# A change to a kernel

A Trainium2 kernel in raw Bass. Each change is traced through the code before it is run; then its result is given, and at the end why.

## The inputs

From the reference program:

~~~python
kernel_name = 'mk_gnn_ffn_d2_gnn_r32_d09f75'
~~~

The reference program's inputs, by name, type and shape:

~~~text
x: float32 [3125, 256]
src: int32 [50000]
dst: int32 [50000]
edge_weight: float32 [50000]
L0_gnn_W1: float32 [256, 256]
L0_gnn_W2: float32 [256, 256]
L0_ffn_gate_w: float32 [256, 8]
L0_ffn_gate_b: float32 [8]
L0_ffn_w1: float32 [8, 256, 1024]
L0_ffn_b1: float32 [8, 1024]
L0_ffn_w2: float32 [8, 1024, 256]
L0_ffn_b2: float32 [8, 256]
L1_gnn_W1: float32 [256, 256]
L1_gnn_a1_src: float32 [4, 64]
L1_gnn_a1_dst: float32 [4, 64]
L1_gnn_b1: float32 [256]
L1_gnn_ln_g: float32 [256]
L1_gnn_ln_b: float32 [256]
L1_gnn_W2: float32 [256, 256]
L1_gnn_a2_src: float32 [1, 256]
L1_gnn_a2_dst: float32 [1, 256]
L1_gnn_b2: float32 [256]
L1_ffn_W_gat: float32 [256, 16]
L1_ffn_att_src: float32 [4, 4]
L1_ffn_att_dst: float32 [4, 4]
L1_ffn_b_gat: float32 [16]
L1_ffn_ln_gamma: float32 [16]
L1_ffn_ln_beta: float32 [16]
L1_ffn_W1: float32 [4, 256, 512]
L1_ffn_b1: float32 [4, 512]
L1_ffn_W2: float32 [4, 512, 256]
L1_ffn_b2: float32 [4, 256]
L1_ffn_edge_index: int32 [2, 32768]
~~~

## The kernel

This version passes the check below. Parts that the changes do not touch are left out, as marked.

~~~python
from contextlib import ExitStack
import concourse.bass as bass
from concourse import mybir
P = 128
D = 256
N = 3125
T = 25
NP_ = T * P
TAIL = N - (T - 1) * P
U = 5
TURNS = T // U
E0 = 50000
B = 7
NBLK = 56
EPAD = NBLK * B * P
ROWE = B * P
DEPTH = 4
AHEAD = 2
NONE = T
VIS = NBLK * T + 4
TURNS2 = NBLK * T // 2 + 1
E1 = 32768
FB = 8
FNBLK = E1 // (FB * P)
NEXP = 8
# ... lines 26 to 40 left out
I32 = mybir.dt.int32
U32 = mybir.dt.uint32
X_ = mybir.AxisListType.X
ds = bass.ds
class Steps:
    def __init__(self, eng, sem, start=0):
        self.eng, self.sem, self.at = eng, sem, start
    def __call__(self, ins):
        ins.then_inc(self.sem, 1)
        self.at = self.at + 1
        self.eng.wait_ge(self.sem, self.at)
# ... lines 52 to 58 left out
        self.nc.clear_and_free_semaphores(self.sems)
        self.nc.all_engine_barrier()
    def sb(self, name, shape, dt=F32):
        return self.ctx.enter_context(self.nc.sbuf_tensor(f"{self.name}_{name}", shape, dt))
    def sem(self, name):
        self.sems.append(self.nc.alloc_semaphore(f"{self.name}_{name}"))
        return self.sems[-1]
class Memory:
    pass
def dup(ap, k):
    p, a = ap.shape
    return ap.rearrange("p (a o) -> p a o", o=1).broadcast_to([p, a, k])
def alloc(nc, ctx, m):
    def sb(name, shape, dt=F32):
        return ctx.enter_context(nc.sbuf_tensor(name, shape, dt))
    m.X = sb("X", [P, T, D])
    m.ACCX = sb("ACC", [P, T + 1, D + GH])
    m.ACC = m.ACCX[:, 0:T, :]
    m.XN = sb("XN", [P, T, D])
    m.iota = sb("iota", [P, NP_ + P])
    m.pcol = sb("pcol", [P, 1])
    m.ident = sb("ident", [P, P])
    m.upper = sb("upper", [P, P])
    m.ones = sb("ones", [P, P])
    m.pen = sb("pen", [P, 1])
    m.own = sb("own", [P, 1])
    m.src = sb("src_t", [P, NBLK, B], U32)
    m.dw = sb("dw_t", [P, NBLK, 2, B])
    m.tiles = sb("tiles", [1, TURNS2], I32)
    m.blocks = sb("blocks", [1, TURNS2], I32)
    m.cum = sb("cum", [1, AHEAD + NBLK], I32)
    m.fsrc = sb("fsrc", [P, FB, FNBLK], U32)
    m.fdst = sb("fdst", [P, FB, FNBLK], U32)
    m.flo = sb("flo", [P, FB, FNBLK])
    m.fhi = sb("fhi", [P, FB, FNBLK])
    m.mean = sb("mean", [P, T])
    m.rstd = sb("rstd", [P, T])
    m.XT = m.XN[:].rearrange("p t d -> p (t d)").rearrange("p (k n) -> p k n", k=2)
    m.vec = sb("vec", [P, 2, D])
    m.gscale = sb("gscale", [P, T])
    m.gidx = sb("gidx", [P, T], U32)
    m.gate = sb("gate", [P, T, KEXP])
    m.EDU = sb("EDU", [P, T, 2 * GH])
    m.EDB = sb("EDB", [P, T + 1, 6 * GH], BF16)
    m.W = {k: sb(f"W_{k}", [P, 2, n]) for k, n in
           (("c1", D), ("c2", D), ("g1", D + 8), ("g2", D + 2), ("gate", 8), ("gat", 24))}
    m.ps = ctx.enter_context(nc.psum_tensor("ps", [P, 8, 512], F32))
def prepare(nc, m, A):
    with Phase(nc, "prep") as f:
        raw = f.sb("raw", [NBLK, 2, ROWE], I32)
        rawf = f.sb("rawf", [NBLK, 3, ROWE])
        fraw = f.sb("fraw", [FNBLK, 2, FB * P], I32)
        frawf = f.sb("frawf", [FNBLK, 4, FB * P])
        bi = f.sb("bi", [NBLK, 2], I32)
        bf = f.sb("bf", [NBLK, 2])
        cnt = f.sb("cnt", [NBLK, 4])
# ... lines 115 to 120 stand in the diff
        s_base = f.sem("base")
        s_vis = f.sem("vis")
        s_r16 = f.sem("r16")
        s_rd = f.sem("rd")
        att = f.sb("att", [P, 4 * D + 32])
        prod = f.sb("prod", [P, 4 * D + 32])
        s_in = f.sem("in")
        s_fill = f.sem("fill")
        s_edge = f.sem("edge")
        s_iota = f.sem("iota")
        s_v = f.sem("v")
        s_tr = f.sem("tr")
        s_cp = f.sem("cp")
        s_row = f.sem("row")
        s_zero = f.sem("zero")
        full = E0 // ROWE
        rest = E0 - full * ROWE
        zrow = 15 * P
        with nc.Block() as block:
            @block.sync
            def _(sp):
                sp.dma_start(m.W["c1"][:], A["L0_gnn_W1"].rearrange("(k p) n -> p k n", p=P)).then_inc(s_in, 16)
                sp.dma_start(m.W["c2"][:], A["L0_gnn_W2"].rearrange("(k p) n -> p k n", p=P)).then_inc(s_in, 16)
                sp.dma_start(m.W["g1"][:, :, 0:D], A["L1_gnn_W1"].rearrange("(k p) n -> p k n", p=P)).then_inc(s_in, 16)
                sp.dma_start(m.W["g2"][:, :, 0:D], A["L1_gnn_W2"].rearrange("(k p) n -> p k n", p=P)).then_inc(s_in, 16)
                sp.dma_start(m.W["gate"][:], A["L0_ffn_gate_w"].rearrange("(k p) n -> p k n", p=P)).then_inc(s_in, 16)
                sp.dma_start(m.W["gat"][:, :, 0:16], A["L1_ffn_W_gat"].rearrange("(k p) n -> p k n", p=P)).then_inc(s_in, 16)
                for k, name in enumerate(("L1_gnn_a1_src", "L1_gnn_a1_dst", "L1_gnn_a2_src", "L1_gnn_a2_dst")):
                    sp.dma_start(att[:, k * D:(k + 1) * D],
                                 A[name].rearrange("a b -> (a b)").partition_broadcast(P)).then_inc(s_in, 16)
                for k, name in enumerate(("L1_ffn_att_src", "L1_ffn_att_dst")):
                    sp.dma_start(att[:, 4 * D + 16 * k:4 * D + 16 * k + 16],
                                 A[name].rearrange("a b -> (a b)").partition_broadcast(P)).then_inc(s_in, 16)
                sp.wait_ge(s_fill, 3)
                for k, name in enumerate(("src", "dst")):
                    sp.dma_start(raw[0:full, k, :], A[name][0:full * ROWE].rearrange("(b e) -> b e", e=ROWE)).then_inc(s_edge, 16)
                    sp.dma_start(raw[full:full + 1, k, 0:rest], A[name][full * ROWE:E0].rearrange("(b e) -> b e", b=1)).then_inc(s_edge, 16)
                sp.dma_start(rawf[0:full, 2, :], A["edge_weight"][0:full * ROWE].rearrange("(b e) -> b e", e=ROWE)).then_inc(s_edge, 16)
                sp.dma_start(rawf[full:full + 1, 2, 0:rest], A["edge_weight"][full * ROWE:E0].rearrange("(b e) -> b e", b=1)).then_inc(s_edge, 16)
                for k in range(2):
                    sp.dma_start(fraw[:, k, :], A["L1_ffn_edge_index"][k].rearrange("(b e) -> b e", e=FB * P)).then_inc(s_edge, 16)
                sp.wait_ge(s_in, 12 * 16)
                sp.wait_ge(s_edge, 8 * 16)
                sp.wait_ge(s_r16, 1)
                sp.dma_start(m.drows[:, :], rows16[:]).then_inc(s_rd, 16)
                sp.wait_ge(s_rd, 16)
            @block.scalar
            def _(act):
                act.wait_ge(s_fill, 4)
                act.dma_start(m.X[:, 0:T - 1, :], A["x"][0:(T - 1) * P, :].rearrange("(t p) d -> p t d", p=P)).then_inc(s_zero, 16)
                act.dma_start(m.X[0:TAIL, T - 1, :], A["x"][(T - 1) * P:N, :]).then_inc(s_zero, 16)
                act.wait_ge(s_fill, 5)
                zero = m.XN[:, 0:15, :]
                for k in range(2):
                    act.dma_start(m.slots[k * zrow:(k + 1) * zrow, :].rearrange("(p a) d -> p a d", p=P), zero).then_inc(s_zero, 16)
                act.dma_start(m.slots[2 * zrow:2 * zrow + P, :], m.XN[:, 0, :]).then_inc(s_zero, 16)
# ... lines 177 to 184 left out
            def _(v):
# ... lines 186 to 190 left out
                step = Steps(v, s_v)
# ... lines 192 to 200 left out
                for k in range(2):
                    for name, heads, base in (("g1", 4, 0), ("g2", 1, 2 * D)):
                        w = m.W[name]
# ... lines 204 to 207 left out
                    for a in range(2):
                        w = m.W["gat"]
                        step(v.tensor_tensor(prod[:, 0:16], w[:, k, 0:16], att[:, 4 * D + 16 * a:4 * D + 16 * a + 16], ALU.mult))
                        step(v.tensor_reduce(w[:, k, 16 + 4 * a:20 + 4 * a],
                                             prod[:, 0:16].rearrange("p (h c) -> p h c", h=4), X_, ALU.add))
                v.wait_ge(s_edge, 8 * 16)
                step(v.tensor_copy(rawf[:, 0:2, :], raw[:]))
                step(v.tensor_reduce(bf[:, 0:1], rawf[:, 1, :], X_, ALU.min))
                step(v.tensor_reduce(bf[:, 1:2], rawf[:, 1, :], X_, ALU.max))
                step(v.tensor_copy(bi[:], bf[:]))
                step(v.tensor_scalar(bi[:], bi[:], 7, None, ALU.logical_shift_right))
                step(v.tensor_copy(bf[:], bi[:]))
                step(v.tensor_copy(frawf[:, 0:2, :], fraw[:]))
                step(v.tensor_scalar(fraw[:, 0, :], fraw[:, 1, :], 7, None, ALU.logical_shift_right))
                step(v.tensor_scalar(fraw[:, 1, :], fraw[:, 1, :], P - 1, None, ALU.bitwise_and))
                step(v.tensor_copy(frawf[:, 2:4, :], fraw[:]))
                v.sem_inc(s_row, 1)
                v.tensor_copy(rows16[:], rawf[:, 1, :]).then_inc(s_r16, 1)
                n = 0
                for k, out in ((0, m.src[:]), (1, m.dw[:, :, 0, :]), (2, m.dw[:, :, 1, :])):
                    n += 1
                    v.wait_ge(s_tr, n)
                    v.tensor_copy(out.rearrange("p b j -> p j b"), m.ps[:, 0, 0:B * NBLK].rearrange("p (j b) -> p j b", j=B)).then_inc(s_cp, 1)
                for k, out in enumerate((m.fsrc, m.fdst, m.fhi, m.flo)):
                    n += 1
                    v.wait_ge(s_tr, n)
                    v.tensor_copy(out[:], m.ps[:, 0, 0:FB * FNBLK].rearrange("p (j b) -> p j b", j=FB)).then_inc(s_cp, 1)
                step(v.tensor_tensor(cnt[:, 0:1], bf[:, 1:2], bf[:, 0:1], ALU.subtract))
                step(v.tensor_scalar(cnt[:, 0:1], cnt[:, 0:1], 1.0, None, ALU.add))
                v.sem_inc(s_base, 1)
                v.wait_ge(s_sum, 1)
                step(v.tensor_copy(cnt[:, 1:2], m.ps[0:NBLK, 1, 0:1]))
                v.sem_inc(s_base, 1)
                step(v.tensor_tensor(cnt[:, 2:3], cnt[:, 1:2], cnt[:, 0:1], ALU.subtract))
                step(v.tensor_tensor(cnt[:, 3:4], bf[:, 0:1], cnt[:, 2:3], ALU.subtract))
                io = m.iota[0:NBLK, 0:VIS]
                step(v.tensor_scalar(inb2[:], io, cnt[:, 1:2], None, ALU.is_lt))
                step(v.scalar_tensor_tensor(out=inb[:], in0=io, scalar=cnt[:, 2:3], in1=inb2[:], op0=ALU.is_ge, op1=ALU.mult))
                v.sem_inc(s_base, 1)
                v.wait_ge(s_sum, 2)
                v.memset(m.cum[:], 0).then_inc(s_vis, 1)
                v.wait_ge(s_vis, 1)
                step(v.tensor_copy(m.cum[:, AHEAD:AHEAD + NBLK], m.ps[0:1, 1, 0:NBLK]))
                for k in range(3):
                    v.wait_ge(s_sum, 3 + k)
                    step(v.tensor_copy(seq[:, k, 1:VIS + 1].rearrange("p (a c) -> p a c", a=3), m.ps[0:1, 2:5, 0:VIS // 3]))
                    v.sem_inc(s_vis, 1)
                tl, bl, on = seq[:, 0, 1:VIS + 1], seq[:, 1, 1:VIS + 1], seq[:, 2, 1:VIS + 1]
                step(v.tensor_tensor(tl, tl, m.iota[0:1, 0:VIS], ALU.add))
                step(v.scalar_tensor_tensor(out=tl, in0=tl, scalar=-float(NONE), in1=on, op0=ALU.add, op1=ALU.mult))
                step(v.tensor_scalar(tl, tl, float(NONE), None, ALU.add))
                step(v.scalar_tensor_tensor(out=bl, in0=bl, scalar=-float(NBLK - 1), in1=on, op0=ALU.add, op1=ALU.mult))
                step(v.tensor_scalar(bl, bl, float(NBLK - 1), None, ALU.add))
                step(v.memset(seq[:, 0, 0:1], float(NONE)))
                def pick(k, at):
                    return seq[:, k, at:at + 2 * TURNS2 - 1:2]
                step(v.scalar_tensor_tensor(out=half[:, 0, :], in0=pick(0, 1), scalar=32.0, in1=pick(0, 0), op0=ALU.mult, op1=ALU.add))
                step(v.scalar_tensor_tensor(out=half[:, 0, :], in0=pick(0, 2), scalar=1024.0, in1=half[:, 0, :], op0=ALU.mult, op1=ALU.add))
# ... lines 266 to 273 stand in the diff
                n = 0
                for k in (0, 1, 2):
                    if n:
                        pe.wait_ge(s_cp, n)
                    for j in range(B):
                        last = pe.transpose(m.ps[:, 0, j * NBLK:(j + 1) * NBLK], rawf[:, k, j * P:(j + 1) * P],
                                            m.ident[0:NBLK, 0:NBLK])
                    last.then_inc(s_tr, 1)
                    n += 1
                for k in range(4):
                    pe.wait_ge(s_cp, n)
                    for j in range(FB):
                        last = pe.transpose(m.ps[:, 0, j * FNBLK:(j + 1) * FNBLK], frawf[:, k, j * P:(j + 1) * P],
                                            m.ident[0:FNBLK, 0:FNBLK])
                    last.then_inc(s_tr, 1)
                    n += 1
                pe.wait_ge(s_base, 1)
                pe.matmul(m.ps[0:NBLK, 1, 0:1], m.upper[0:NBLK, 0:NBLK], cnt[:, 0:1], start=True, stop=True).then_inc(s_sum, 1)
                pe.wait_ge(s_base, 2)
                pe.transpose(m.ps[0:1, 1, 0:NBLK], cnt[:, 1:2], m.ident[0:NBLK, 0:NBLK]).then_inc(s_sum, 1)
                pe.wait_ge(s_base, 3)
                for k, col in enumerate((cnt[:, 3:4], m.pcol[0:NBLK, 0:1], m.ones[0:NBLK, 0:1])):
                    pe.wait_ge(s_vis, k + 1)
                    for a in range(3):
                        last = pe.matmul(m.ps[0:1, 2 + a, 0:VIS // 3], col, inb[:, a * (VIS // 3):(a + 1) * (VIS // 3)],
                                         start=True, stop=True)
                    last.then_inc(s_sum, 1)
def row_moments(nc, m, name, src):
    with Phase(nc, name) as f:
        st = f.sb("st", [P, U, 6])
        mv = f.sb("mv", [P, U, 2])
        s_st = f.sem("st")
        s_mv = f.sem("mv")
        s_cp = f.sem("cp")
        s_v = f.sem("v")
        s_sq = f.sem("sq")
        s_turn = f.sem("turn")
        with nc.Block() as block:
            @block.vector
            def _(v):
                with v.Fori(0, TURNS) as i:
                    for j in range(U):
                        v.bn_stats(st[:, j, :], src[:, ds(U * i + j, 1), :]).then_inc(s_st, 1)
                    v.wait_ge(s_cp, 2 * i)
                    for j in range(U):
                        v.wait_ge(s_st, U * i + j + 1)
                        v.sem_inc(s_turn, 1)
                        v.bn_aggr(mv[:, j, :], st[:, j, :]).then_inc(s_mv, 1)
                    v.wait_ge(s_mv, U * i + U)
                    v.tensor_copy(m.mean[:, ds(U * i, U)], mv[:, :, 0]).then_inc(s_cp, 1)
                    v.tensor_scalar(m.rstd[:, ds(U * i, U)], mv[:, :, 1], EPS, None, ALU.add).then_inc(s_cp, 1)
                v.wait_ge(s_sq, 1)
                v.reciprocal(m.rstd[:], m.rstd[:]).then_inc(s_v, 1)
            @block.scalar
            def _(act):
                act.wait_ge(s_cp, 2 * TURNS)
                act.activation(m.rstd[:], m.rstd[:], ACT.Sqrt).then_inc(s_sq, 1)
def project(nc, m, name, kind, w, cols, heads=0, table=None, vecs=None):
    full = cols + heads
    with Phase(nc, name) as f:
# ... lines 334 to 342 left out
        s_v = f.sem("v")
# ... lines 344 to 347 left out
        with nc.Block() as block:
            @block.sync
            def _(sp):
                if table is not None:
# ... lines 352 to 358 left out
            def _(v):
                step = Steps(v, s_v)
                with v.Fori(0, TURNS) as i:
                    for j in range(U):
# ... lines 363 to 368 left out
                            continue
                        src = m.X[:, ds(t, 1), :] if kind == "ln" else m.ACC[:, ds(t, 1), 0:D]
                        ins = v.tensor_scalar(xs[:, j, :], src, m.mean[:, ds(t, 1)], m.rstd[:, ds(t, 1)],
                                              ALU.subtract, ALU.mult)
                        if kind == "relu":
                            base = 3 * t
                            ins.then_inc(s_v, 1)
                            v.wait_ge(s_v, base + 1)
                            v.tensor_tensor(xs[:, j, :], xs[:, j, :], vecs[0], ALU.mult).then_inc(s_v, 1)
                            v.wait_ge(s_v, base + 2)
                            v.tensor_tensor(xs[:, j, :], xs[:, j, :], vecs[1], ALU.add).then_inc(s_v, 1)
                            v.wait_ge(s_v, base + 3)
                            ins = v.tensor_scalar(xs[:, j, :], xs[:, j, :], 0.0, None, ALU.max)
                        ins.then_inc(s_xs, 1)
            @block.scalar
            def _(act):
                act.sem_inc(s_xt, U)
                act.sem_inc(s_out, U)
                if keep_x:
                    act.sem_inc(s_keep, U)
                with act.Fori(0, TURNS) as i:
                    for j in range(U):
                        t = U * i + j
                        if keep_x:
                            act.wait_ge(s_xs, t + 1)
                            act.copy(m.XN[:, ds(t, 1), :], xs[:, j, :]).then_inc(s_keep, 1)
                        act.wait_ge(s_tr, U + t + 1)
                        act.wait_ge(s_mm, t + 1)
                        pt = p_turn(j).rearrange("p (k n) -> p k n", k=2)
                        if keep_xt:
                            act.copy(m.XT[:, :, ds(P * t, P)], pt)
                        act.copy(xt[:, j, :, :], pt).then_inc(s_xt, 1)
                    for j in range(U):
                        t = U * i + j
                        act.wait_ge(s_mm, U + t + 1)
                        if heads:
                            act.copy(m.EDU[:, ds(t, 1), 0:heads], m.ps[:, j, cols:full])
                        act.copy(m.ACC[:, ds(t, 1), 0:cols], m.ps[:, j, 0:cols]).then_inc(s_out, 1)
            @block.tensor
            def _(pe):
                pe.sem_inc(s_tr, U)
                pe.sem_inc(s_mm, U)
                with pe.Fori(0, TURNS) as i:
                    for j in range(U):
                        t = U * i + j
                        pe.wait_ge(s_xs, t + 1)
                        pe.wait_ge(s_out, t + 1)
                        for k in range(2):
                            ins = pe.transpose(p_turn(j)[:, k * P:(k + 1) * P], xs[:, j, k * P:(k + 1) * P], m.ident[:])
                        ins.then_inc(s_tr, 1)
                    for j in range(U):
                        t = U * i + j
                        pe.wait_ge(s_xt, U + t + 1)
                        for k in range(2):
                            ins = pe.matmul(m.ps[:, j, 0:full], xt[:, j, k, :], w[:, k, 0:full],
# ... lines 424 to 435 stand in the diff
def feed(sp, m, ix, s_ix, s_rows, s_ready, s_used, s_free, rows=None, s_rowsin=None, s_dready=None):
    def load(b, q, waits=True):
        if waits:
            before = sp.value_load(m.cum[0:1, ds(b - AHEAD, 1)], min_val=0, max_val=NBLK * T)
            sp.wait_ge(s_used, before + 1)
            sp.sem_inc(s_free, 1)
        sp.dma_start(ix[:, q, :], m.src[:, ds(b, 1), :]).then_inc(s_ix[q], 16)
        if rows is not None:
            sp.dma_start(rows[:, q, :], m.drows[ds(b, 1), :].rearrange("o n -> (o n)").partition_broadcast(P)).then_inc(s_rowsin[q], 16)
    def passed(turn, q):
        if rows is not None:
            sp.wait_ge(s_rowsin[q], 16 * (turn + 1))
            sp.sem_inc(s_dready, 1)
        sp.wait_ge(s_rows[q], 16 * B * (turn + 1))
        sp.sem_inc(s_ready, 1)
    for b in range(AHEAD):
        load(b, b, waits=False)
    with sp.Fori(0, NBLK // DEPTH - 1) as i:
        for q in range(DEPTH):
            load(DEPTH * i + q + AHEAD, (q + AHEAD) % DEPTH)
            passed(i, q)
    for q in range(DEPTH):
        if q + AHEAD < DEPTH:
            load(NBLK - DEPTH + q + AHEAD, q + AHEAD)
        passed(NBLK // DEPTH - 1, q)
def gather_rows(pool, G, ix, table, s_ix, s_rows, s_turn):
    with pool.Fori(0, NBLK // DEPTH) as i:
        for q in range(DEPTH):
            pool.wait_ge(s_ix[q], 16 * (i + 1))
            pool.sem_inc(s_turn, 1)
            for j in range(B):
                pool.indirect_dma_start(
                    out=G[:, q, j, :], out_offset=None, in_=table[:, :],
                    in_offset=bass.IndirectOffsetOnAxis(ap=ix[:, q, j:j + 1], axis=0),
                ).then_inc(s_rows[q], 16)
def convolve(nc, m, name, table):
    with Phase(nc, name) as f:
        G = f.sb("G", [P, DEPTH, B, D])
        ix = f.sb("ix", [P, DEPTH, B], U32)
        dw = f.sb("dw", [P, 2, 2, B])
        S = f.sb("S", [P, 2, B, P])
        s_zero = f.sem("zero")
        s_ix = [f.sem(f"ix{q}") for q in range(DEPTH)]
        s_rows = [f.sem(f"rows{q}") for q in range(DEPTH)]
        s_ready = f.sem("ready")
        s_free = f.sem("free")
        s_turn = f.sem("turn")
        s_dw = f.sem("dw")
        s_S = f.sem("S")
        s_mm = f.sem("mm")
        s_add = f.sem("add")
        with nc.Block() as block:
            @block.sync
            def _(sp):
                feed(sp, m, ix, s_ix, s_rows, s_ready, s_mm, s_free)
            @block.gpsimd
            def _(pool):
                gather_rows(pool, G, ix, table, s_ix, s_rows, s_turn)
            @block.vector
            def _(v):
                v.memset(m.ACC[:], 0.0).then_inc(s_zero, 1)
                v.wait_ge(s_zero, 1)
                v.sem_inc(s_add, 1)
                def place(n, p, t, b):
                    if n is not p:
                        v.wait_ge(s_mm, n)
                        v.wait_ge(s_S, n - 1)
                    v.tensor_copy(dw[:, p, :, :], m.dw[:, ds(b, 1), :, :].rearrange("p o a j -> p (o a) j")).then_inc(s_dw, 1)
                    v.wait_ge(s_dw, n + 1)
                    for j in range(B):
                        ins = v.tensor_scalar(S[:, p, j, :], m.iota[:, ds(P * t, P)], dw[:, p, 0, j:j + 1],
                                              dw[:, p, 1, j:j + 1], ALU.is_equal, ALU.mult)
                    ins.then_inc(s_S, 1)
                def add(n, p, t):
                    v.wait_ge(s_mm, n + 2)
                    v.wait_ge(s_add, n + 1)
                    v.tensor_tensor(m.ACCX[:, ds(t, 1), 0:D], m.ACCX[:, ds(t, 1), 0:D],
                                    m.ps[:, p:p + 1, 0:D], ALU.add).then_inc(s_add, 1)
                t, b = visit_turn(nc, v, m, 0)
                place(0, 0, t[1], b[0])
                place(1, 1, t[2], b[1])
                add(0, 0, t[1])
# ... lines 518 to 527 left out
            def _(pe):
                pe.sem_inc(s_mm, 1)
                turns = visit_turns(pe, m)
                with pe.Fori(0, turns) as i:
                    t, b = visit_turn(nc, pe, m, i)
                    for p in range(2):
# ... lines 534 to 536 left out
                        for j in range(B):
                            ins = pe.matmul(m.ps[:, p, 0:D], S[:, p, j, :], G[:, ds(b[p] % DEPTH, 1), j, :],
                                            start=(j == 0), stop=(j == B - 1))
                        ins.then_inc(s_mm, 1)
def self_loops(nc, m, name, hc, H, edu_table, loops):
    with Phase(nc, name) as f:
        es = f.sb("es", [P, T, H])
# ... lines 544 to 547 left out
        s_v = f.sem("v")
# ... lines 549 to 556 left out
        with nc.Block() as block:
            @block.vector
            def _(v):
                step = Steps(v, s_v)
                step(v.tensor_copy(es[:], m.ACC[:, :, hc:hc + H]))
                step(v.tensor_scalar(es[:, T - 1, :], es[:, T - 1, :], m.pen[:, 0:1], None, ALU.add))
                v.tensor_reduce(top[:], es[:].rearrange("p t h -> p h t"), X_, ALU.max).then_inc(s_top, 1)
# ... lines 564 to 568 left out
                if edu_table is None:
                    rest = m.EDU[:, :, 0:2 * H]
                    step(v.tensor_copy(left[:], rest))
                    for k in range(3):
                        part = m.EDB[:, 0:T, 2 * H * k:2 * H * (k + 1)]
                        step(v.tensor_copy(part, left[:]))
                        if k < 2:
                            step(v.tensor_tensor(left[:], left[:], part, ALU.subtract))
# ... lines 577 to 598 left out
            def _(sp):
                sp.wait_ge(s_edu, 1)
                if edu_table is None:
                    return
                sp.dma_start(edu_table.rearrange("(t p) c -> p t c", p=P), m.EDU[:, :, 0:2 * H]).then_inc(s_dma, 16)
                sp.wait_ge(s_dma, 16)
def edge_weights(v, act_sem, exp_sem, step, z, g_es, d_ed, d_bound):
    step(v.tensor_tensor(z, g_es, d_ed, ALU.add))
    step(v.scalar_tensor_tensor(out=z, in0=z, scalar=SLOPE, in1=z, op0=ALU.mult, op1=ALU.max))
    v.tensor_tensor(z, z, d_bound, ALU.subtract).then_inc(act_sem, 1)
def attend(nc, m, name, H, table):
    W = D + H
    with Phase(nc, name) as f:
        G = f.sb("G", [P, DEPTH, B, W])
        ix = f.sb("ix", [P, DEPTH, B], U32)
        rows = f.sb("rows", [P, DEPTH, ROWE], U16)
        M = f.sb("M", [P, 2, B, W])
        S = f.sb("S", [P, 2, B, P])
        ST = f.sb("ST", [P, 2, B, P], BF16)
        tcol = f.sb("tcol", [P, T + 1])
        eb = f.sb("eb", [P, 2, B, 2 * H])
        z = f.sb("z", [P, 2, B, H])
        s_ix = [f.sem(f"ix{q}") for q in range(DEPTH)]
        s_rows = [f.sem(f"rows{q}") for q in range(DEPTH)]
        s_rowsin = [f.sem(f"rowsin{q}") for q in range(DEPTH)]
        s_dready = f.sem("dready")
        s_ready = f.sem("ready")
        s_free = f.sem("free")
        s_turn = f.sem("turn")
        s_col = f.sem("col")
        s_ST = f.sem("ST")
        s_ed = f.sem("ed")
        s_v = f.sem("v")
        s_z = f.sem("z")
        s_w = f.sem("w")
        s_S = f.sem("S")
        s_msg = f.sem("msg")
        s_mm = f.sem("mm")
        s_add = f.sem("add")
        with nc.Block() as block:
            @block.sync
            def _(sp):
                feed(sp, m, ix, s_ix, s_rows, s_ready, s_msg, s_free, rows, s_rowsin, s_dready)
            @block.gpsimd
            def _(pool):
                gather_rows(pool, G, ix, table, s_ix, s_rows, s_turn)
            @block.scalar
            def _(act):
                turns = visit_turns(act, m)
                with act.Fori(0, turns) as i:
                    for p in range(2):
                        n = 2 * i + p
                        act.wait_ge(s_z, n + 1)
                        act.wait_ge(s_mm, n + 1)
                        act.activation(M[:, p, :, D:W], z[:, p, :, :], ACT.Exp).then_inc(s_w, 1)
            @block.vector
            def _(v):
                v.tensor_scalar(tcol[:], m.iota[:, 0:(T + 1) * P:P], m.pcol[:, 0:1], None, ALU.add).then_inc(s_col, 1)
                v.wait_ge(s_col, 1)
                v.sem_inc(s_msg, 1)
# ... lines 659 to 697 stand in the diff
                    v.tensor_tensor(m.ACCX[:, ds(t, 1), 0:W], m.ACCX[:, ds(t, 1), 0:W],
# ... lines 699 to 711 stand in the diff
            def _(pe):
                pe.sem_inc(s_mm, 2)
                def find(n, p, t):
                    pe.wait_ge(s_ST, n + 1)
                    if n is not p:
                        pe.wait_ge(s_v, 4 * n - 7)
                    for j in range(B):
                        ins = pe.matmul(m.ps[:, 2 + p, j * 6 * H:(j + 1) * 6 * H], ST[:, p, j, :],
                                        m.EDB[:, ds(t, 1), 0:6 * H], start=True, stop=True)
                    ins.then_inc(s_ed, 1)
                def sums(n, p):
                    pe.wait_ge(s_S, n + 1)
                    pe.wait_ge(s_msg, n + 2)
                    if n is not p:
                        pe.wait_ge(s_add, n)
                    for j in range(B):
                        ins = pe.matmul(m.ps[:, p, 0:W], S[:, p, j, :], M[:, p, j, :],
                                        start=(j == 0), stop=(j == B - 1))
                    ins.then_inc(s_mm, 1)
# ... lines 731 to 745 stand in the diff
        bias = f.sb("bias", [P, D])
        none = f.sb("none", [P, T, H])
        s_dma = f.sem("dma")
        s_v = f.sem("v")
        with nc.Block() as block:
            @block.sync
            def _(sp):
                sp.dma_start(bias[:], bias_ap.partition_broadcast(P)).then_inc(s_dma, 16)
                sp.wait_ge(s_dma, 16)
            @block.vector
            def _(v):
                step = Steps(v, s_v)
                den = m.ACC[:, :, D:D + H]
                a = m.ACC[:, :, 0:D]
                step(v.tensor_scalar(none[:], den, 0.0, None, ALU.is_equal))
                step(v.tensor_tensor(den, den, none[:], ALU.add))
                step(v.reciprocal(den, den))
                a4 = a.rearrange("p t (h c) -> p t h c", h=H)
                r4 = den.rearrange("p t (h o) -> p t h o", o=1).broadcast_to([P, T, H, D // H])
                step(v.tensor_tensor(a4, a4, r4, ALU.mult))
                v.wait_ge(s_dma, 16)
                step(v.tensor_tensor(a, a, bias[:].rearrange("p (o d) -> p o d", o=1).broadcast_to([P, T, D]), ALU.add))
                if to_x:
                    step(v.tensor_tensor(m.X[:], m.X[:], a, ALU.add))
def route(nc, m, A):
    with Phase(nc, "rt") as f:
        bias = f.sb("bias", [P, NEXP])
        L = f.sb("L", [P, T, NEXP])
        OH = f.sb("OH", [P, T, NEXP])
        tmp = f.sb("tmp", [P, T, NEXP])
        tot = f.sb("tot", [P, T, NEXP])
        top = f.sb("top", [P, T])
        node = f.sb("node", [P, T])
        pos = f.sb("pos", [P, T])
        ex = f.sb("ex", [P, T])
        kept = f.sb("kept", [P, T])
        a = f.sb("a", [P, T])
        idx = f.sb("idx", [P, T], U32)
        s_dma = f.sem("dma")
        s_v = f.sem("v")
        s_io = f.sem("io")
        s_l = f.sem("l")
        s_e = f.sem("e")
        s_oh = f.sem("oh")
        s_mm = f.sem("mm")
        s_idx = f.sem("idx")
        s_put = f.sem("put")
        with nc.Block() as block:
            @block.sync
            def _(sp):
                sp.dma_start(bias[:], A["L0_ffn_gate_b"].partition_broadcast(P)).then_inc(s_dma, 16)
            @block.gpsimd
            def _(pool):
                pool.iota(node[:], [[P, T]], base=NEXP * CAP, channel_multiplier=1,
                          allow_small_or_imprecise_dtypes=True).then_inc(s_io, 1)
                pool.wait_ge(s_idx, 1)
# ... lines 802 to 817 left out
            def _(v):
                step = Steps(v, s_v)
                v.wait_ge(s_dma, 16)
                eb = [P, T, NEXP]
                step(v.tensor_tensor(L[:], m.ACC[:, :, 0:NEXP],
                                     bias[:].rearrange("p (o e) -> p o e", o=1).broadcast_to(eb), ALU.add))
                step(v.tensor_reduce(top[:], L[:], X_, ALU.max))
                step(v.tensor_tensor(OH[:], L[:], dup(top[:], NEXP), ALU.is_equal))
                io8 = m.iota[:, 0:NEXP].rearrange("p (o e) -> p o e", o=1).broadcast_to(eb)
# ... lines 827 to 857 left out
def experts(nc, m, A):
    FT = HID // P
    with Phase(nc, "ex") as f:
# ... lines 861 to 880 left out
        s_turn = f.sem("turn")
# ... lines 882 to 963 left out
def combine(nc, m):
    with Phase(nc, "cb") as f:
        r = f.sb("r", [P, U, D])
        r2 = f.sb("r2", [P, U, D])
        fin = f.sb("fin", [P, U, D], I32)
        s_g = [f.sem(f"g{k}") for k in range(TURNS)]
        s_v = f.sem("v")
        with nc.Block() as block:
# ... lines 972 to 978 left out
            def _(v):
                step = Steps(v, s_v)
# ... lines 981 to 993 left out
def gate_attend(nc, m):
    H, HC = GH, 16
    W = HC + H
    with Phase(nc, "ga") as f:
        G = f.sb("G", [P, 2, FB, W])
# ... lines 999 to 1006 left out
        R = f.sb("R", [P, FB, T, W])
        zz = f.sb("zz", [P, T * W])
        s_stage = f.sem("stage")
        s_rows = [f.sem(f"rows{q}") for q in range(2)]
# ... lines 1011 to 1016 left out
        s_turn = f.sem("turn")
        s_v = f.sem("v")
        s_zero = f.sem("zero")
        s_end = f.sem("end")
        with nc.Block() as block:
            @block.scalar
            def _(act):
# ... lines 1024 to 1029 left out
                def weights(b, q):
                    act.wait_ge(s_z, b + 1)
                    act.activation(G[:, q, :, HC:W], z[:], ACT.Exp).then_inc(s_w, 1)
# ... lines 1033 to 1041 left out
            def _(pool):
                with pool.Fori(0, FNBLK // 2) as i:
                    for q in range(2):
                        pool.wait_ge(s_stage, 4 * (2 * i + q) + 4)
                        pool.sem_inc(s_turn, 1)
                        for j in range(FB):
                            pool.indirect_dma_start(
                                out=G[:, q, j, :], out_offset=None, in_=m.gtable[:, :],
# ... lines 1050 to 1056 left out
            def _(v):
                v.memset(zz[:], 0.0).then_inc(s_zero, 1)
                with v.Fori(0, FNBLK // 2) as i:
                    for q in range(2):
# ... lines 1061 to 1068 left out
                        edge_weights(v, s_z, s_w, Steps(v, s_v, 2 * b), z[:], G[:, q, :, HC:W],
                                     DD[:, q, :, 0:H], DD[:, q, :, H:2 * H])
                        v.wait_ge(s_w, b + 1)
                        g4 = G[:, q, :, 0:HC].rearrange("p j (h c) -> p j h c", h=H)
                        w4 = G[:, q, :, HC:W].rearrange("p j (h o) -> p j h o", o=1).broadcast_to([P, FB, H, HC // H])
                        v.tensor_tensor(g4, g4, w4, ALU.mult).then_inc(s_m, 1)
                        v.wait_ge(s_m, b + 1)
                        v.wait_ge(s_S, 2 * b + 2)
                        for j in range(FB):
                            val = G[:, q, j:j + 1, :].broadcast_to([P, T, W])
                            v.tensor_tensor(R[:, j, :, :], dup(hot[:, j, :], W), val, ALU.mult).then_inc(s_R, 1)
            @block.tensor
            def _(pe):
                pe.sem_inc(s_mm, 2 * FB)
                pe.wait_ge(s_zero, 1)
                pe.matmul(m.ps[:, 0, 0:T * W], zz[:, 0:P], zz[:], start=True, stop=False)
                with pe.Fori(0, FNBLK // 2) as i:
                    for q in range(2):
                        b = 2 * i + q
                        for j in range(FB):
                            pe.wait_ge(s_R, FB * b + j + 1)
                            pe.matmul(m.ps[:, 0, 0:T * W], S[:, j, :], R[:, j, :, :].rearrange("p t w -> p (t w)"),
                                      start=False, stop=False).then_inc(s_mm, 1)
                pe.matmul(m.ps[:, 0, 0:T * W], zz[:, 0:P], zz[:], start=False, stop=True).then_inc(s_end, 1)
        with nc.Block() as block:
            @block.vector
            def _(v):
                a = m.ACC[:, :, 0:W]
                v.tensor_tensor(a, a, m.ps[:, 0, 0:T * W].rearrange("p (t w) -> p t w", w=W), ALU.add).then_inc(s_v, 1)
def gates(nc, m, A):
    C = 16
    with Phase(nc, "gt") as f:
# ... lines 1101 to 1113 left out
        s_v = f.sem("v")
# ... lines 1115 to 1118 left out
        with nc.Block() as block:
# ... lines 1120 to 1130 left out
            def _(v):
                step = Steps(v, s_v)
# ... lines 1133 to 1174 left out
def second_experts(nc, m, A, out):
# ... lines 1176 to 1178 left out
    with Phase(nc, "e2") as f:
# ... lines 1180 to 1196 left out
        s_turn = f.sem("turn")
# ... lines 1198 to 1300 left out
def program(nc, A, out, upto=99):
# ... lines 1302 to 1304 left out
    m.drows = nc.dram_tensor("drows", (NBLK, ROWE), U16).ap()
# ... lines 1306 to 1310 left out
    with ctx:
# ... lines 1312 to 1314 left out
        project(nc, m, "p0", "ln", m.W["c1"], D, table=m.support[0])
        convolve(nc, m, "c0", m.support[0])
        project(nc, m, "p1", "acc", m.W["c2"], D, table=m.support[1])
# ... lines 1318 to 1322 left out
        project(nc, m, "route", "ln", m.W["gate"], NEXP)
# ... lines 1324 to 1330 left out
        project(nc, m, "p2", "ln", m.W["g1"], D + 4, heads=4, table=m.atable[0])
# ... lines 1332 to 1338 left out
        project(nc, m, "p3", "relu", m.W["g2"], D + 1, heads=1, table=m.atable[1],
# ... lines 1340 to 1346 left out
        project(nc, m, "gatep", "ln", m.W["gat"], 20, heads=4, table=m.gtable)
# ... lines 1348 to 1371 left out
~~~

## The check

Each version is built for the chip and then run in the instruction-level simulator with its race detector on. The run must end, and the outputs must be finite and agree with the reference within bounds. A version can fail by a data race, a semaphore race, a deadlock, NaN or inf, wrong values, a read of memory that it has not written, or a refusal by the build. The simulator fills memory that was never written with NaN and refuses most reads of bytes that still belong to an earlier tile.

## Change 1, to the kernel above

~~~diff
--- before.py
+++ after.py
@@ -115,6 +115,7 @@
         inb = f.sb("inb", [NBLK, VIS])
         inb2 = f.sb("inb2", [NBLK, VIS])
         seq = f.sb("seq", [1, 3, VIS + 1])
+        fifth = f.sb("fifth", [1, TURNS2], I32)
         half = f.sb("half", [1, 2, TURNS2])
         rows16 = f.sb("rows16", [NBLK, ROWE], U16)
         s_sum = f.sem("sum")
@@ -266,8 +267,12 @@
                 step(v.scalar_tensor_tensor(out=half[:, 0, :], in0=pick(0, 3), scalar=32768.0, in1=half[:, 0, :], op0=ALU.mult, op1=ALU.add))
                 step(v.scalar_tensor_tensor(out=half[:, 1, :], in0=pick(1, 2), scalar=64.0, in1=pick(1, 1), op0=ALU.mult, op1=ALU.add))
                 step(v.scalar_tensor_tensor(out=half[:, 1, :], in0=pick(1, 3), scalar=4096.0, in1=half[:, 1, :], op0=ALU.mult, op1=ALU.add))
+                step(v.scalar_tensor_tensor(out=half[:, 1, :], in0=pick(1, 4), scalar=262144.0, in1=half[:, 1, :], op0=ALU.mult, op1=ALU.add))
                 step(v.tensor_copy(m.tiles[:], half[:, 0, :]))
                 step(v.tensor_copy(m.blocks[:], half[:, 1, :]))
+                step(v.tensor_copy(fifth[:], pick(0, 4)))
+                step(v.tensor_scalar(fifth[:], fifth[:], 20, None, ALU.logical_shift_left))
+                step(v.tensor_tensor(m.tiles[:], m.tiles[:], fifth[:], ALU.bitwise_or))
             @block.tensor
             def _(pe):
                 pe.wait_ge(s_row, 1)
@@ -424,12 +429,12 @@
                                             start=(k == 0), stop=(k == 1))
                         ins.then_inc(s_mm, 1)
 def visit_turn(nc, eng, m, i):
-    tiles = eng.value_load(m.tiles[0:1, ds(i, 1)], min_val=0, max_val=(1 << 20) - 1)
-    blocks = eng.value_load(m.blocks[0:1, ds(i, 1)], min_val=0, max_val=(1 << 18) - 1)
+    tiles = eng.value_load(m.tiles[0:1, ds(i, 1)], min_val=0, max_val=(1 << 25) - 1)
+    blocks = eng.value_load(m.blocks[0:1, ds(i, 1)], min_val=0, max_val=(1 << 24) - 1)
     def part(packed, k, bits, top):
         return nc.s_assert_within(eng.snap(packed // (1 << bits * k) % (1 << bits)), 0, top,
                                   skip_runtime_bounds_check_because="packed from smaller values")
-    return [part(tiles, k, 5, NONE) for k in range(4)], [part(blocks, k, 6, NBLK - 1) for k in range(3)]
+    return [part(tiles, k, 5, NONE) for k in range(5)], [part(blocks, k, 6, NBLK - 1) for k in range(4)]
 def visit_turns(eng, m):
     total = eng.value_load(m.cum[0:1, AHEAD + NBLK - 1:AHEAD + NBLK], min_val=NBLK, max_val=NBLK * T)
     return eng.snap((total + 1) // 2)
@@ -659,39 +664,48 @@
                 v.sem_inc(s_add, 1)
                 def turned(n, p, t, b):
                     v.wait_ge(s_dready, b + 1)
-                    if n is not p:
-                        v.wait_ge(s_ed, n - 1)
                     v.tensor_scalar(ST[:, p, :, :].rearrange("p j e -> p (j e)"),
                                     rows[:, ds(b % DEPTH, 1), :].rearrange("p o e -> p (o e)"),
                                     tcol[:, ds(t, 1)], None, ALU.is_equal).then_inc(s_ST, 1)
-                def visit(n, p, t, b, t_next, b_next, t_last):
-                    q = b % DEPTH
+                def score1(n, p):
                     v.wait_ge(s_ed, n + 1)
                     v.tensor_reduce(eb[:, p, :, :], m.ps[:, 2 + p, 0:B * 6 * H].rearrange("p (j k c) -> p j c k", j=B, k=3),
                                     X_, ALU.add).then_inc(s_v, 1)
+                def score2(n, p, b):
                     v.wait_ge(s_v, 4 * n + 1)
                     v.wait_ge(s_ready, b + 1)
-                    es = G[:, ds(q, 1), :, D:W].rearrange("p o j h -> p (o j) h")
+                    es = G[:, ds(b % DEPTH, 1), :, D:W].rearrange("p o j h -> p (o j) h")
+                    v.tensor_tensor(z[:, p, :, :], es, eb[:, p, :, 0:H], ALU.add).then_inc(s_v, 1)
+                def score3(n, p):
+                    v.wait_ge(s_v, 4 * n + 2)
                     zp = z[:, p, :, :]
-                    v.tensor_tensor(zp, es, eb[:, p, :, 0:H], ALU.add).then_inc(s_v, 1)
-                    v.wait_ge(s_v, 4 * n + 2)
                     v.scalar_tensor_tensor(out=zp, in0=zp, scalar=SLOPE, in1=zp, op0=ALU.mult, op1=ALU.max).then_inc(s_v, 1)
+                def score4(n, p):
                     v.wait_ge(s_v, 4 * n + 3)
+                    zp = z[:, p, :, :]
                     v.tensor_tensor(zp, zp, eb[:, p, :, H:2 * H], ALU.subtract).then_inc(s_v, 1)
+                def score5(n, p):
                     v.wait_ge(s_v, 4 * n + 4)
+                    zp = z[:, p, :, :]
                     v.tensor_scalar(zp, zp, 0.0, None, ALU.min).then_inc(s_z, 1)
-                    turned(n + 1, 1 - p, t_next, b_next)
+                def visit(n, p, t, b, b_next, t_after, b_after, t_last):
+                    score1(n + 1, 1 - p)
                     v.wait_ge(s_mm, n + 1)
                     io = m.iota[:, ds(P * t, P)].rearrange("p (o c) -> p o c", o=1).broadcast_to([P, B, P])
                     dst = m.dw[:, ds(b, 1), 0:1, :].rearrange("p o a j -> p (o a j)")
                     v.tensor_tensor(S[:, p, :, :], io, dup(dst, P), ALU.is_equal).then_inc(s_S, 1)
+                    score2(n + 1, 1 - p, b_next)
+                    turned(n + 2, p, t_after, b_after)
+                    score3(n + 1, 1 - p)
                     v.wait_ge(s_w, n + 1)
-                    g4 = G[:, ds(q, 1), :, 0:D].rearrange("p o j (h c) -> p (o j) h c", h=H)
+                    g4 = G[:, ds(b % DEPTH, 1), :, 0:D].rearrange("p o j (h c) -> p (o j) h c", h=H)
                     m4 = M[:, p, :, 0:D].rearrange("p j (h c) -> p j h c", h=H)
                     w4 = M[:, p, :, D:W].rearrange("p j (h o) -> p j h o", o=1).broadcast_to([P, B, H, D // H])
                     v.tensor_tensor(m4, g4, w4, ALU.mult).then_inc(s_msg, 1)
+                    score4(n + 1, 1 - p)
                     if t_last is not None:
                         add(n - 1, 1 - p, t_last)
+                    score5(n + 1, 1 - p)
                 def add(n, p, t):
                     v.wait_ge(s_mm, n + 3)
                     v.wait_ge(s_add, n + 1)
@@ -699,13 +713,19 @@
                                     m.ps[:, p:p + 1, 0:W], ALU.add).then_inc(s_add, 1)
                 t, b = visit_turn(nc, v, m, 0)
                 turned(0, 0, t[1], b[0])
-                visit(0, 0, t[1], b[0], t[2], b[1], None)
-                visit(1, 1, t[2], b[1], t[3], b[2], t[1])
+                turned(1, 1, t[2], b[1])
+                score1(0, 0)
+                score2(0, 0, b[0])
+                score3(0, 0)
+                score4(0, 0)
+                score5(0, 0)
+                visit(0, 0, t[1], b[0], b[1], t[3], b[2], None)
+                visit(1, 1, t[2], b[1], b[2], t[4], b[3], t[1])
                 turns = visit_turns(v, m)
                 with v.Fori(1, turns) as i:
                     t, b = visit_turn(nc, v, m, i)
-                    visit(2 * i, 0, t[1], b[0], t[2], b[1], t[0])
-                    visit(2 * i + 1, 1, t[2], b[1], t[3], b[2], t[1])
+                    visit(2 * i, 0, t[1], b[0], b[1], t[3], b[2], t[0])
+                    visit(2 * i + 1, 1, t[2], b[1], b[2], t[4], b[3], t[1])
                 t, b = visit_turn(nc, v, m, turns)
                 add(2 * turns - 1, 1, t[0])
             @block.tensor
@@ -731,15 +751,16 @@
                 t, b = visit_turn(nc, pe, m, 0)
                 find(0, 0, t[1])
                 find(1, 1, t[2])
+                find(2, 0, t[3])
                 sums(0, 0)
-                find(2, 0, t[3])
+                find(3, 1, t[4])
                 sums(1, 1)
                 turns = visit_turns(pe, m)
                 with pe.Fori(1, turns) as i:
                     t, b = visit_turn(nc, pe, m, i)
-                    find(2 * i + 1, 1, t[2])
+                    find(2 * i + 2, 0, t[3])
                     sums(2 * i, 0)
-                    find(2 * i + 2, 0, t[3])
+                    find(2 * i + 3, 1, t[4])
                     sums(2 * i + 1, 1)
 def finish_attention(nc, m, name, H, bias_ap, to_x):
     with Phase(nc, name) as f:
~~~

### Trace

1. Hunks in order:
 - `prepare` gains `fifth`, [1, 701] I32.
 - The packing adds `pick(1, 4)` at weight 262144, then `fifth` copied, shifted by 20 and OR-ed into `m.tiles`.
 - `visit_turn` widens its bounds and returns five tiles and four blocks, in `convolve` and `attend`.
 - `turned` loses its `s_ed` wait. The score chain is cut into `score1` to `score5` (s_ed, s_v, s_ready, s_z; eb, z, banks 2 and 3). `visit` scores n+1 and calls `turned(n + 2, ...)`.
 - The vector prologue and loop pass `t[4]`, `b[3]`.
 - PE moves `find` one visit further ahead.

2. Space in `prepare`, in bytes per partition.
 - Persistent: X 25600, ACC 26·260·4 = 27040 (GH = 4), XN 25600, iota 13312, ident/upper/ones 1536, pcol/pen/own 12, src 1568, dw 3136, tiles and blocks 5608, cum 232, four f-tensors 4096, mean/rstd 200, vec 2048, gscale/gidx 200, gate 400 (KEXP left out; 4 experts in `L1_ffn_W1`), EDU 800, EDB 1248, W 1066·8 = 8528. Sum about 121164.
 - Phase: raw 7168, rawf 10752, fraw 8192, frawf 16384, bi/bf/cnt 32, inb and inb2 11232, seq 16860, half 5608, rows16 1792, att and prod 8448, fifth 2804. Sum 89272.
 - Total about 210436. The Trainium skill's SBUF page gives about 208 KiB usable, 212992. It fits by about 2.5 KB, less small padding.

3. Does `pick(k, 4)` run out of `seq`? The slice is 4:4+1401:2, so indices 4 to 1404, 701 elements; `seq` has 1405 columns, all set through 1404. It stays inside.

4. Is the packing exact? Blocks: at most 63·(1+64+4096+262144) < 2^24, exact in fp32. Tiles: four fields below 2^20 in fp32. The fifth value is shifted and OR-ed as int32; the Trainium skill's page on DVE operands says logical shifts and OR are exact on raw bits in bit-vector mode. Each op is wrapped in `step`, so none reads a stale result. Turn i then holds tiles of visits 2i-1 to 2i+3 and blocks of visits 2i to 2i+3. `b[3]` is the block of visit 2i+3, matching `t[4]`. Closed.

5. Does `turned(n + 2, p, ...)` overwrite ST[p] while `find(n)` reads it? `visit(n)` opens with `score1(n + 1)`, which waits `s_ed >= n + 2`. Since `find(n)` is the increment to n+1, it is finished. The removed wait is covered. `turned(0)` and `turned(1)` write fresh slots.

6. Banks 2 and 3: `find(2, 0)` waits `s_v >= 1`, `score1(0)` done; `find(3, 1)` waits 5, `score1(1)` done. In general `4 * n - 7` = 4(n-2)+1. Scores stay in order, four increments per visit, and `score5(n)` waits 4n+4 before `score1(n+1)` issues. PSUM is not shared at one time.

7. z: `score2(n+1)` writes z[1-p], last read by the Exp of visit n-1. `visit(n-1)` waited `s_w >= n`. Closed. eb[1-p]: its last reader, `score4(n-1)`, was waited on by `score5(n-1)`. Closed.

8. PE against vector without the feed: find 0, 1, then find(2) needs s_ST 3, given by `turned(2)` in `visit(0)`. sums(0) needs S(0) and msg(0). find(3) needs s_ST 4, in `visit(1)` before its `add`. `add(0)` waits s_mm 3, sums(0). `visit(2)` waits s_ed 4, and find(3) comes after sums(0). That cycle is free. At the end turned and find both reach visit 2·turns+1.

9. Now `feed`. Can `v.wait_ge(s_dready, b + 1)` for visit n+2 be met before msg(n)? On SP, block B is treated as load(B+2), then passed(B); only passed(B) gives dready B+1. `load(b)` reads `cum[b - AHEAD]` and waits `s_used >= before + 1`, with s_used = s_msg, started at 1. `m.cum[:, AHEAD:]` holds the inclusive running total of visits: `cnt[:, 2:3]` is total minus own count, the start. So load(B+2) reads cum[B], the total through block B-2, and demands the message of the last visit of block B-2.

10. Old order: `visit(n)` asked for dready of the block of n+1, at most b+1, before msg(n). passed(b+1) needs load(b+3), hence only messages through block b-1. Satisfied.

11. New order: `visit(n)` calls `turned(n + 2, ...)` before the multiply that increments s_msg. If n is the last visit of block b and block b+1 has a single visit, visit n+2 is in block b+2. dready b+3 comes from passed(b+2), behind load(b+4), which waits for msg(n). The vector queue holds msg(n) behind that same wait. This is a cycle.

12. Does such a block occur? The visits of a block are the tiles from the min to the max of dst within 896 edges. 50000 edges over 3125 nodes give about 2048 edges per 128-node tile, so with dst sorted a tile covers about 2.3 blocks and many blocks have one visit. The input generator is not printed. `gate_attend` uses a one-hot over all T tiles for its edges, whereas this list is walked by min-to-max range, a scheme that pays only for sorted dst. With unsorted dst each block would span about 25 tiles and the cycle would not appear.

13. First trips with sorted dst: block 0 in tile 0, block 1 (edges 896 to 1791) in tile 0, block 2 in tiles 0 and 1. Visits 0, 1, 2 are in blocks 0, 1, 2. SP: load(0), load(1); load(2) reads cum[0] = 0, passes; passed(0); load(3) reads cum[1] = 0; passed(1), giving dready 2, ready 2; load(4) reads cum[2] = 1 and waits s_msg >= 2. s_msg is 1. Vector: `score2(1, 1, b[1])` waits ready 2, passes; `turned(2, 0, t[3], b[2])` waits dready 3. Only passed(2), behind load(4), gives it. PE waits at find(2) for s_ST 3. ACT did Exp(0) and waits for s_z 2. All stop.

14. Could another fault come first? `prepare` and `convolve` take legal values; `convolve` keeps its old use of t and b. More registers are taken per `visit_turn` (nine fields instead of seven); the printed lines do not show a limit. The forecast is a hang in the first `attend`, in `visit(0)` or at the first single-visit block whose predecessor has just ended, conditional only on dst being sorted, which the kernel's structure strongly implies.

Verdict before the run: it deadlocks (chance of passing: 10 in 100).

### Result

The version deadlocked.

~~~text
DeadlockException: Deadlock detected!
simulate(): machine quiescent with 5 timeline(s) still parked — deadlock:
  Core 0: DVE waits for SP, SP waits for DVE.
  The program has branches, so an instruction said to be still to come may never run.
  Core 0: DVE is stuck at I-9663 (FusedRegOps, just before kernel.py:667): t2_dready (Sem112) is 2 and must be >= 3. SP I-4590 (EventSemaphore, just after kernel.py:449) adds 1 on each pass of its loop, and SP is stuck in that loop at I-4648; 7 more instructions would add to it.
  Core 0: SP is stuck at I-4648 (EventSemaphore, just before kernel.py:447): t2_msg (Sem123) is 1 and must be >= 2. DVE I-5032 (TensorTensor, kernel.py:704) would add 1, but comes 5 instructions after I-9663, where DVE is stuck; 3 more instructions would add to it.
  Core 0: PE is stuck at I-5446 (EventSemaphore, just before kernel.py:739): t2_ST (Sem117) is 2 and must be >= 3. DVE I-5012 (TensorScalarPtr, kernel.py:667) would add 1, but comes 2 instructions after I-9663, where DVE is stuck; 3 more instructions would add to it.
  Core 0: ACT is stuck at I-4881 (EventSemaphore, just before kernel.py:658): t2_z (Sem120) is 1 and must be >= 2. DVE I-5040 (TensorScalarPtr, kernel.py:690) would add 1, but comes 7 instructions after I-9663, where DVE is stuck; 3 more instructions would add to it.
  Core 0: PL is stuck at I-4762 (EventSemaphore, just before kernel.py:472): t2_ix0 (Sem100) is 16 and must be >= 32. SP I-4657 (DMACopy, kernel.py:447) would add 16, but comes 2 instructions after I-4648, where SP is stuck.
~~~

## Trying a fix

Steps 11 and 13 found it: DVE wants t2_dready 3 in `turned(2, ...)`, SP wants t2_msg 2 before `passed(2)`, and the multiply giving that message stands behind `turned`. Issuing `turned(n + 2, ...)` after the multiply breaks the cycle; relaxing `feed` would risk slot reuse.

~~~diff
--- before.py
+++ after.py
@@ -696,5 +696,4 @@
                     v.tensor_tensor(S[:, p, :, :], io, dup(dst, P), ALU.is_equal).then_inc(s_S, 1)
                     score2(n + 1, 1 - p, b_next)
-                    turned(n + 2, p, t_after, b_after)
                     score3(n + 1, 1 - p)
                     v.wait_ge(s_w, n + 1)
@@ -703,4 +702,5 @@
                     w4 = M[:, p, :, D:W].rearrange("p j (h o) -> p j h o", o=1).broadcast_to([P, B, H, D // H])
                     v.tensor_tensor(m4, g4, w4, ALU.mult).then_inc(s_msg, 1)
+                    turned(n + 2, p, t_after, b_after)
                     score4(n + 1, 1 - p)
                     if t_last is not None:
~~~

Visit n+2 lies at most in block b+2; its `passed` needs messages only through block b, now issued. `score2(n + 1)` needs at most block b+1, thus messages through b-1. `find(n + 2)` waits for the later ST, but `add(n - 1)` needs only `sums(n - 1)`, queued before it. ST reuse stays covered by `score1`. No space or count changes; the remaining risk is a hidden race or a fault in left-out lines. Chance of passing: 90 in 100.

The patched version passed the check.

The run confirms that moving `turned(n + 2, ...)` behind the multiply breaks the cycle; the patched version was not run on a chip. It cures the fault and gives up only the place of the ST comparison ahead of the message. "relaxing `feed` would risk slot reuse" is too wide: it holds for loading before the messages arrive, not for raising `s_dready` before the `s_used` wait of a later load. `convolve` has no `s_dready` wait to mend.

## Why change 1 failed

The rule comes from the code: a queue runs in order, so an increment must not stand behind a wait that the increment itself has to release. Before the change, looking one visit ahead asked at most for passed(b+1), whose load(b+3) needs messages only through block b-1. The Trainium skill's page on debugging hangs lists unsatisfiable semaphore waits as a cause, so a chip would hang too (not run).

The trace in hindsight. One detail is too wide: step 3 says that all columns of `seq` are set, but column 0 is written only in plane 0 (`seq[:, 0, 0:1]`); `pick(k, 4)` starts at column 4, so its conclusion stands. Steps 11 and 13 decided the case and hold. Recounted: 210436 bytes in step 2, 2556 below 212992; step 4's bound on the packed value, 63·266305 = 16777215; step 3's last index, 1404.

Step 12 rested on a guess, sorted dst, since the input generator is not printed. The message settles what matters: blocks 0 and 1 have one visit each. The doubts on space in step 2 and on registers in step 14 are settled for the build, because the program was built and reached the simulator. The pass of the patched version, which leaves the packing, bank and `z` lines as the change wrote them, agrees with steps 4 to 7.

To carry over. When a change makes a consumer look further ahead, compare the farthest block it asks for before releasing its current one with what the producer waits for before handing that block over, taking the fewest visits per block.
